# A change to a kernel

A Trainium2 kernel in raw Bass. Each change is traced through the code before it is run; then its result is given, and at the end why.

## The inputs

The reference program's inputs, by name, type and shape:

~~~text
x: float32 [4, 128, 64, 160]
L0_conv_w1: float32 [128, 128]
L0_conv_b1: float32 [128]
L0_conv_g1: float32 [128]
L0_conv_be1: float32 [128]
L0_conv_m1: float32 [128]
L0_conv_v1: float32 [128]
L0_conv_off_w: float32 [27, 256, 3, 3]
L0_conv_off_b: float32 [27]
L0_conv_dcn_w: float32 [128, 128, 3, 3]
L0_conv_dcn_b: float32 [128]
L0_conv_g2: float32 [128]
L0_conv_be2: float32 [128]
L0_conv_m2: float32 [128]
L0_conv_v2: float32 [128]
L1_conv_kernel_td: float32 [128, 1, 9, 128]
L1_conv_kernel_dt: float32 [128, 1, 9, 128]
L1_conv_kernel_lr: float32 [128, 1, 9, 128]
L1_conv_kernel_rl: float32 [128, 1, 9, 128]
~~~

## The kernel

This version passes the check below. Parts that the changes do not touch are left out, as marked.

~~~python
from contextlib import ExitStack
import numpy as np
import concourse.bass as bass
from concourse import mybir
F32 = mybir.dt.float32
F32R = mybir.dt.float32r
I32 = mybir.dt.int32
U32 = mybir.dt.uint32
ALU = mybir.AluOpType
ACT = mybir.ActivationFunctionType
B, C, H, W = 4, 128, 64, 160
WP = W + 2
P = 128
PIX = H * WP
TILES = PIX // P
GROUPS = TILES // 3
GW = 3 * P
TAPS = 9
TG = 24
FLIP = TG * 512
FEAT = (H + 2) * WP + 2
FRONT = WP + 1
NTR = FRONT + FLIP
BACKS = (0, WP, 1, WP + 1)
N_EDGE = 40
CH = 27
BR = 4
BANDS = H // BR
SH, SW = H + 8, W + 8
# ... lines 30 to 37 stand in the diff
    c[:, at:at + P] = np.eye(P, dtype=np.float32)
    at += P
    c[:, at:at + P] = np.kron(np.eye(32), np.full((4, 4), 0.25)).astype(np.float32)
    at += P
    pos = np.arange(TILES)[None, :] * P + np.arange(P)[:, None]
    c[:, at:at + 2 * TILES] = np.stack([pos // WP, pos % WP], -1).reshape(P, -1)
    at += 2 * TILES
    tap = np.arange(TAPS)
# ... lines 46 to 55 stand in the diff
              for n, rows in enumerate((NTR, NTR, 2 * NTR))]
    table_of = [(tables[0], 0), (tables[1], 0), (tables[2], 0), (tables[2], NTR)]
    x_pos = nc.dram_tensor("x_pos", (P, B * PIX), F32, kind="Internal").ap()
    feat_pos = nc.dram_tensor("feat_pos", (P, B * PIX), F32, kind="Internal").ap()
    mid_pos = nc.dram_tensor("mid_pos", (P, B * PIX), F32, kind="Internal").ap()
    wts_d = nc.dram_tensor("wts_d", (P, B * TILES * TAPS * 4), F32, kind="Internal").ap()
    idx_d = nc.dram_tensor("idx_d", (P, B * TILES * TAPS), U32, kind="Internal").ap()
    mid_img = mid_pos.rearrange("p (b h w) -> p b h w", b=B, w=WP)
    with ExitStack() as ctx:
        def sb(name, shape, dt=F32):
            return ctx.enter_context(nc.sbuf_tensor(name, shape, dt))
        def sem(name):
            return ctx.enter_context(nc.semaphore(name))
        cst = sb("cst", [P, N_CONST])
        prm = sb("prm", [P, 10])
        w1_sb = sb("w1_sb", [P, C])
        offw_sb = sb("offw_sb", [P, 6, 96])
        offb_sb = sb("offb_sb", [P, CH])
        dcn_sb = sb("dcn_sb", [P, TAPS, C])
        bn = sb("bn", [P, 8])
        at = 0
        ident = cst[:, at:at + P]
        at += P
        avg4 = cst[:, at:at + P]
        at += P
        yx_of = cst[:, at:at + 2 * TILES].rearrange("p (t v) -> p t v", v=2)
        at += 2 * TILES
# ... lines 83 to 90 stand in the diff
        dev = sb("dev", [P, 4])
        norm = sb("norm", [P, 2, 2])
        SHARED = CH * 149 + GW + 2 + 2048
        arena = sb("arena", [P, FLIP + FEAT + SHARED])
        def carve(start):
            at = [start]
            def part(n):
                a = arena[:, at[0]:at[0] + n]
                at[0] += n
                assert at[0] <= FLIP + FEAT + SHARED
                return a
            return part
        part = carve(0)
        flip = part(FLIP)
        feat = part(FEAT)
        raw = part(4 * BR * WP).rearrange("p (s r w) -> p s r w", s=4, w=WP)
        fband = part(2 * BR * W).rearrange("p (s r w) -> p s r w", s=2, w=W)
        part = carve(FLIP + FEAT)
        ysb = part(GW + 2)
        off = part(CH * 27).rearrange("p (t o) -> p t o", o=27)
        pyx = part(CH * 18)
        fl_f = part(CH * 18)
        gt = part(CH * 18)
        mask = part(CH * 9)
        wa, wb = gt[:, 0:CH * 9], gt[:, CH * 9:CH * 18]
        wout = part(CH * 36)
        ridx = part(CH * 9)
        stage = part(2 * 512).rearrange("p (s n) -> p s n", s=2)
        tband = part(2 * 512).rearrange("p (s t c) -> p s t c", s=2, c=C)
        part = carve(0)
        state = part(2 * SH * SW).rearrange("p (b h w) -> p b h w", b=2, w=SW)
        wstage = part(TAPS * C)
        xres_flat = part(2 * XR * W)
        xres = xres_flat.rearrange("p (s r w) -> p s r w", s=2, w=W)
        fl_i = sb("fl_i", [P, CH * 18], I32)
        iout = sb("iout", [P, CH * 9], U32)
        wcol = (wstage, xres_flat[:, 0:TAPS * C])
        sw_hi = sb("sw_hi", [P, TAPS, C], F32R)
        sw_lo = sb("sw_lo", [P, TAPS, C], F32R)
        row_hi = sb("row_hi", [P, 2, SW], F32R)
        row_lo = sb("row_lo", [P, 2, SW], F32R)
        col = sb("col", [P, 2, 2, SH])
        corners = sb("corners", [P, 3, TAPS, 4 * C])
        wts = sb("wts", [P, 3, TAPS, 4])
        idx = sb("idx", [P, 3, TAPS], U32)
        res = sb("res", [P, 3, 2, P])
        pre = sb("pre", [P, 3, P])
        mid = sb("mid", [P, 3, P])
        samp = sb("samp", [P, 3, 3, P])
# ... lines 140 to 143 left out
        pa = bank("pa", [P, 512])
        pb = bank("pb", [P, 512])
        pl = bank("pl", [P, 512])
        pc = bank("pc", [P, 512])
        const_in = sem("const_in")
# ... lines 149 to 161 left out
        flipped = sem("flipped")
        feat_mm = sem("feat_mm")
        feat_done = sem("feat_done")
        feat_saved = sem("feat_saved")
        staged = sem("staged")
        turned = sem("turned")
        tband_ready = sem("tband_ready")
        edge_saved = sem("edge_saved")
# ... lines 170 to 176 stand in the diff
        wout_ready = sem("wout_ready")
        wout_saved = sem("wout_saved")
        iout_saved = sem("iout_saved")
        wts_in = [sem(f"wts_in{s}") for s in range(3)]
        idx_in = [sem(f"idx_in{s}") for s in range(3)]
        res_in = [sem(f"res_in{s}") for s in range(3)]
        fetched = [sem(f"fetched{s}") for s in range(3)]
        fetch_begun = sem("fetch_begun")
        scaled = sem("scaled")
        blended = sem("blended")
# ... lines 187 to 209 left out
        V_STEPS, H_STEPS = H - 1, W - 1
        NXR = H // XR
        LAST = B * GROUPS
        def before(g, j):
            return (g, j - 1) if j else (g - 1, 2)
        def program(e, loop):
            def alone(parts):
                for _, part in parts:
                    part()
            def group(g, items=([], [], []), first=False, hooks=((), (), ())):
                for j in range(3):
                    e.tile(g, j, first and j == 0, first, hooks[j], items[j])
            def later(parts):
                return [(at + 4.5, part) for at, part in parts]
# ... lines 224 to 242 left out
            def groups(g0, n, items):
                cuts = [0, *(g - g0 for g in (GROUPS, 2 * GROUPS) if g0 < g < g0 + n), n]
                for start, stop in zip(cuts, cuts[1:]):
                    if g0 + start == GROUPS:
# ... lines 247 to 251 left out
            def finish_first():
                for g in range(3):
                    group(g, three_offsets(0, 1, g), first=(g == 0))
# ... lines 255 to 310 left out
            for sweep in range(2):
                e.sweep_weights(0, sweep)
                with loop(0, 5) as i:
                    hooks = row_hooks(0, sweep, 10 * i, 10, 6)
                    for k in range(2):
                        group(2 * i + (g0 + k), hooks=hooks[3 * k:3 * k + 3])
                hooks = row_hooks(0, sweep, 50, V_STEPS - 50, 6)
                for k in range(2):
                    group(g0 + 10 + k, hooks=hooks[3 * k:3 * k + 3])
                g0 += 12
            e.turn_corner(0)
            for sweep in range(2, 4):
                e.sweep_weights(0, sweep)
                with loop(0, 12) as i:
                    group(i + g0, hooks=col_hooks(0, sweep, 12 * i, 12))
                group(g0 + 12, hooks=col_hooks(0, sweep, 144, H_STEPS - 144))
# ... lines 327 to 348 left out
            for sweep in range(2, 4):
                e.sweep_weights(1, sweep)
                with loop(0, H_STEPS // 2) as i:
                    for q in range(2):
                        e.col_step(1, sweep, 2 * i + q, (q + H_STEPS * sweep) % 2)
                e.col_step(1, sweep, H_STEPS - 1, (H_STEPS - 1 + H_STEPS * sweep) % 2)
            for im in range(2):
                e.sweep_end(1, im)
# ... lines 357 to 362 stand in the diff
            def no_parts(self, *a):
                return []
            start = end = begin = image_norm = save_feat = offsets_begin = nothing
            statistics = band_load = band = table_rows = offsets = state_stats = no_parts
            weights = save_weights = gate = tile = last_tile = sweep_clear = state_load = state_norm = nothing
            normalize_state = first_row = sweep_weights = row_step = row_rest = turn_corner = col_step = sweep_end = nothing
        def row_count(p, sweep, t):
            return t + (2 * p + sweep) * V_STEPS
        def col_count(p, sweep, t):
            return t + (2 * p + sweep - 2) * H_STEPS
        def row_at(sweep, t):
            return bass.ds(t + 5, 1) if sweep == 0 else bass.ds(t * -1 + (4 + H - 2), 1)
        def col_at(sweep, t):
            return bass.ds(t + 5, 1) if sweep == 2 else bass.ds(t * -1 + (4 + W - 2), 1)
        block = ctx.enter_context(nc.Block())
        @block.sync
# ... lines 379 to 385 stand in the diff
                        sp.sem_inc(count, 16 * FREE)
                    sp.dma_start(cst[:], consts).then_inc(const_in, 16)
                    sp.dma_start(prm[:], params).then_inc(const_in, 16)
                    sp.dma_start(w1_sb[:], w1t).then_inc(const_in, 16)
                    sp.dma_start(offw_sb[:], offw).then_inc(const_in, 16)
                    sp.dma_start(offb_sb[:], offb.partition_broadcast(P)).then_inc(const_in, 16)
                    sp.dma_start(dcn_sb[:], dcnw).then_inc(const_in, 16)
                    sp.wait_ge(zeroed, 1)
                    for corner, back in enumerate(BACKS):
                        for lo, hi in ((0, FRONT - back), (NTR - back, NTR)):
                            for r in range(lo, hi, P):
                                n = min(P, hi - r)
                                for rows, row0 in table_of:
                                    sp.dma_start(rows[row0 + r:row0 + r + n, corner * C:(corner + 1) * C],
                                                 tband[0:n, 0, 0]).then_inc(edge_saved, 16)
                def gate(self, b, c):
                    sp.wait_ge(wout_saved, 16 * (3 * b + c + 1))
                    sp.wait_ge(iout_saved, 16 * (3 * b + c + 1))
                    sp.wait_ge(feat_saved, 16 * (b + 1))
                    for s in range(4):
                        sp.wait_ge(raw_saved[s], 64 * (b + 1) + 16 * FREE)
                def store_mid(self, g, j):
                    sp.wait_ge(mid_ready, 3 * g + (j + 1))
                    sp.dma_start(mid_pos[:, bass.ds(g * GW + j * P, P)], mid[:, j, :]).then_inc(mid_saved[j], 16)
                def tile(self, g, j, first, first_group, hooks, items):
                    if not first_group:
                        sp.wait_ge(blended, 81 * g + 27 * (j - 2))
                    sp.dma_start(wts[:, j], wts_d[:, bass.ds(g * 108 + j * 36, 36)].rearrange("p (k c) -> p k c", c=4)).then_inc(wts_in[j], 16)
                    if not first_group:
                        sp.wait_ge(fetched[j], 144 * g)
                    sp.dma_start(idx[:, j], idx_d[:, bass.ds(g * 27 + j * 9, 9)]).then_inc(idx_in[j], 16)
                    if not first_group:
                        self.store_mid(g - 1, j)
                    sp.dma_start(res[:, j, 0, :], feat_pos[:, bass.ds(g * GW + j * P, P)]).then_inc(res_in[j], 16)
                    sp.dma_start(res[:, j, 1, :], x_pos[:, bass.ds(g * GW + j * P, P)]).then_inc(res_in[j], 16)
# ... lines 421 to 423 left out
                def sweep_weights(self, p, sweep):
                    sp.wait_ge(pads_zero, 1)
                    if sweep < 2:
                        sp.wait_ge(wstage_split, 2 * (2 * p + sweep))
                    if sweep == 0 and p:
                        sp.wait_ge(col_mm, H_STEPS * 2 * p)
                    if sweep == 2:
                        sp.wait_ge(wstage_split, 2 * (2 * p + 2))
                    if sweep == 3 and p:
                        for s in range(2):
                            sp.wait_ge(out_saved[s], 16 * (NXR * p + FREE))
                    if sweep == 3:
                        sp.dma_start(wcol[1], sweepw[:, sweep]).then_inc(wleft_in, 16)
                    else:
                        sp.dma_start(wstage, sweepw[:, sweep]).then_inc(wstage_in, 16)
                def sweep_end(self, p, im):
                    sp.wait_ge(col_mm, 2 * H_STEPS * (p + 1))
                    with sp.Fori(0, NXR // 2) as i:
                        for s in range(2):
                            sp.wait_ge(out_saved[s], 16 * i + 16 * ((NXR // 2) * (2 * p + im) + FREE))
                            sp.dma_start(xres[:, s], mid_img[:, 2 * p + im, bass.ds((2 * i + s) * XR, XR), 0:W]).then_inc(xres_in[s], 16)
                def end(self):
                    for s in range(2):
                        sp.wait_ge(out_saved[s], 16 * ((NXR // 2) * B + FREE))
            program(Loads(), sp.Fori)
        @block.gpsimd
        def _(pool):
            class Gathers(Idle):
                def start(self):
                    pool.memset(flip, 0.0).then_inc(flip_zero, 1)
                def gate(self, b, c):
# ... lines 455 to 457 left out
                    for s in range(2):
                        pool.wait_ge(tband_saved[s], 64 * (TG // 2) * (b + 1 if b < 2 else B) + 16 * FREE)
                def tile(self, g, j, first, first_group, hooks, items):
# ... lines 461 to 463 left out
                    pool.sem_inc(fetch_begun, 1)
                    for k in range(TAPS):
                        pool.indirect_dma_start(
                            out=corners[:, j, k, :], out_offset=None, in_=self.table,
                            in_offset=bass.IndirectOffsetOnAxis(ap=idx[:, j, k:k + 1], axis=0)).then_inc(fetched[j], 16)
            program(Gathers(), pool.Fori)
        @block.tensor
        def _(pe):
            def group_average(n):
                for k in range(2):
                    pe.wait_ge(stat_step, 5 * n + 1 + 2 * k)
                    src = mv[:, 0:1] if k == 0 else dev[:, 1:2]
                    pe.matmul(pa[:, k:k + 1], avg4, src, start=True, stop=True).then_inc(avg_mm, 1)
            def turn(g, j, u, first):
                pe.wait_ge(blended, 81 * g + (27 * j + 9 * (u + 1)))
                if not first:
                    pe.wait_ge(samp_ready, 9 * g + (3 * j + u - 2))
                for k in range(3):
                    mm = pe.transpose(pt[u][:, k * P:(k + 1) * P], corners[:, j, 3 * u + k, 0:C], ident)
                mm.then_inc(pt_mm, 1)
            def product(g, j, u):
# ... lines 485 to 487 left out
                for k in range(3):
                    mm = pe.matmul(pacc[:, 0:P], dcn_sb[:, 3 * u + k, :], samp[:, u, k, :],
                                   start=(u == 0 and k == 0), stop=(u == 2 and k == 2))
                mm.then_inc(acc_mm, 1)
            class Products(Idle):
                def start(self):
                    pe.wait_ge(const_in, 96)
                def image_norm(self, b):
                    pe.wait_ge(off_done, GROUPS * b + FREE)
# ... lines 497 to 499 left out
                def band(self, b, i, q):
                    def products(s):
                        n = 4 * i + (BANDS * b + 2 * q + s)
                        pe.wait_ge(f_ready, n + 1)
                        pe.wait_ge(feat_done, n + FREE)
                        for h, ps in enumerate((pa, pb)):
                            mm = pe.matmul(ps[:, 0:2 * W], w1_sb[:], fband[:, s, 2 * h:2 * h + 2, :], start=True, stop=True)
                        mm.then_inc(feat_mm, 1)
                    return [(1.8, lambda: products(0)), (3.2, lambda: products(1))]
                def save_feat(self, b):
                    pe.wait_ge(feat_done, BANDS * (b + 1) + FREE)
                def table_rows(self, b, m):
                    def turn_rows(s, ps):
                        pe.wait_ge(staged, 2 * m + (TG * b + s + 1))
                        pe.wait_ge(tband_ready, 2 * m + (TG * b + s + 1))
                        for t in range(4):
                            mm = pe.transpose(ps[:, t * P:(t + 1) * P], stage[:, s, t * P:(t + 1) * P], ident)
                        mm.then_inc(turned, 1)
                    return [(1.2, lambda: turn_rows(0, pl)), (2.2, lambda: turn_rows(1, pc))]
                def offsets(self, b, c, i):
                    n = i + (GROUPS * b + 9 * c)
                    def convolve():
                        pe.wait_ge(y_ready, n + FREE)
                        for k in range(6):
                            src = (flip, feat)[k // 3]
# ... lines 525 to 539 stand in the diff
                        (0.5, lambda: product(*before(g, j), 1)),
                        (1.5, lambda: product(*before(g, j), 2))]
                    own = [(2.9, lambda: turn(g, j, 0, first)), (5.9, lambda: turn(g, j, 1, first)),
                           (6.5, lambda: product(g, j, 0))]
                    spots = hook_spots(len(hooks))
                    ahead = [(spots[i - 1] + 0.1 if i else -1.0,
                              lambda i=i: hooks[i][0]()) for i in range(len(hooks))]
                    for _, piece in sorted(lag + own + ahead + items, key=lambda at: at[0]):
                        piece()
# ... lines 549 to 552 left out
                def state_norm(self, p, im):
                    pe.wait_ge(off_done, GROUPS * B + FREE)
# ... lines 555 to 563 left out
                def row_step(self, p, sweep, t, par):
                    n = row_count(p, sweep, t)
                    pe.wait_ge(row_hi_ready, n + (p + 1))
                    for part in range(3):
                        if part == 2:
                            pe.wait_ge(row_lo_ready, n + (p + 1))
                        for k in range(TAPS):
                            mm = pe.matmul((pl, pc)[par][:, 0:2 * W], (sw_lo if part == 1 else sw_hi)[:, k, :],
                                           (row_lo if part == 2 else row_hi)[:, :, k:k + W],
                                           start=(part == 0 and k == 0), stop=(part == 2 and k == TAPS - 1))
                    mm.then_inc(row_mm, 1)
                def col_step(self, p, sweep, t, par):
                    n = col_count(p, sweep, t)
                    pe.wait_ge(col_ready, n + (p + 1))
                    for k in range(TAPS):
                        mm = pe.matmul(pl[:, 0:2 * H], wcol[sweep - 2].rearrange("p (k o) -> p k o", o=C)[:, k, :], col[:, par, :, k:k + H],
                                       start=(k == 0), stop=(k == TAPS - 1))
                    mm.then_inc(col_mm, 1)
            program(Products(), pe.Fori)
        @block.scalar
        def _(act):
# ... lines 585 to 596 stand in the diff
                if not first:
                    act.wait_ge(acc_mm, 9 * g + (3 * j + u - 2))
                act.copy(samp[:, u].rearrange("p k n -> p (k n)"), pt[u][:, 0:3 * P]).then_inc(samp_ready, 1)
            def normalize(g, j):
                act.wait_ge(acc_mm, 9 * g + (3 * j + 3))
                if not (isinstance(g, int) and g == 0):
                    act.wait_ge(mid_ready, 3 * g + (j - 2))
                act.activation(pre[:, j], pacc[:, 0:P], ACT.Identity, bias=c2, scale=inv2).then_inc(pre_ready, 1)
            class Activations(Idle):
# ... lines 606 to 614 left out
                def load(self, b, at, q, second):
                    if second:
                        for s in range(2):
                            act.wait_ge(raw_saved[2 * q + s], 16 * at + 16 * (4 * b + FREE))
                    else:
                        act.wait_ge(raw_used, 4 * at + (16 * b + 2 * q + 1))
                    for s in range(2):
                        rows = bass.ds(at * 16 + (8 * q + 4 * s), BR)
# ... lines 623 to 630 left out
                def image_norm(self, b):
# ... lines 632 to 634 left out
                    act.wait_ge(conv_mm, GROUPS * b)
# ... lines 636 to 644 left out
                def band(self, b, i, q):
                    def normalize_bands():
                        for s in range(2):
# ... lines 648 to 651 left out
                            act.activation(fband[:, s], raw[:, slot, :, 0:W], ACT.Identity, bias=norm[:, 0, 1:2],
                                           scale=norm[:, 0, 0:1]).then_inc(f_ready, 1)
                        for s in range(2):
                            slot = 2 * q + s
                            act.wait_ge(f_ready, 4 * i + (BANDS * b + 2 * q + s + 1))
                            act.dma_start(x_pos[:, bass.ds(i * 16 * WP + (b * PIX + (8 * q + 4 * s) * WP), BR * WP)],
                                          raw[:, slot].rearrange("p r w -> p (r w)")).then_inc(raw_saved[slot], 16)
                    def keep_feat(s):
                        act.wait_ge(feat_mm, 4 * i + (BANDS * b + 2 * q + s + 1))
                        for h, ps in enumerate((pa, pb)):
                            rows = feat[:, bass.ds((i * 16 + (8 * q + 4 * s + 2 * h + 1)) * WP, 2 * WP)].rearrange("p (r w) -> p r w", w=WP)
                            op = act.activation(rows[:, :, 1:1 + W], ps[:, 0:2 * W].rearrange("p (r w) -> p r w", w=W),
                                                ACT.Identity, bias=c1, scale=inv1)
                        op.then_inc(feat_done, 1)
                    return [(0.5, normalize_bands), (2.6, lambda: keep_feat(0)), (4.0, lambda: keep_feat(1))]
                def save_feat(self, b):
                    act.wait_ge(feat_done, BANDS * (b + 1) + FREE)
                    act.dma_start(feat_pos[:, b * PIX:(b + 1) * PIX], feat[:, WP + 1:WP + 1 + PIX]).then_inc(feat_saved, 16)
                    for s in range(2):
                        act.wait_ge(tband_saved[s], 64 * (TG // 2) * b + 16 * FREE)
                def table_rows(self, b, m):
                    def keep_rows(s, ps):
                        act.wait_ge(turned, 2 * m + (TG * b + s + 3))
                        act.wait_ge(tband_saved[s], 64 * m + (64 * (TG // 2) * b + 16 * FREE))
                        act.copy(tband[:, s].rearrange("p t c -> p (t c)"), ps[:, 0:512]).then_inc(tband_ready, 1)
                    def store_rows(s):
                        act.wait_ge(tband_ready, 2 * m + (TG * b + s + 3))
                        for corner, back in enumerate(BACKS):
                            table, row0 = table_of[b]
                            rows = table[bass.ds(m * 1024 + (row0 + FRONT - back + 512 * s), 512), corner * C:(corner + 1) * C]
                            act.dma_start(rows.rearrange("(t p) c -> p t c", p=P), tband[:, s]).then_inc(tband_saved[s], 16)
                    return [(1.6, lambda: keep_rows(0, pl)), (2.7, lambda: keep_rows(1, pc)),
                            (2.8, lambda: store_rows(0)), (3.6, lambda: store_rows(1))]
                def offsets(self, b, c, i):
# ... lines 686 to 692 stand in the diff
                    for s in range(4):
                        act.wait_ge(raw_saved[s], 64 * (b + 1) + 16 * FREE)
                def weights(self, b, c):
                    act.wait_ge(off_done, GROUPS * b + 9 * (c + 1) + FREE)
                    act.wait_ge(calc, 14 * (3 * b + c))
                    act.activation(mask.rearrange("p (t k) -> p t k", k=9), off[:, :, 18:27], ACT.Sigmoid).then_inc(mask_ready, 1)
                def save_weights(self, b, c):
                    act.wait_ge(wout_ready, 2 * (3 * b + c + 1))
                    t0 = b * TILES + c * CH
                    act.dma_start(wts_d[:, t0 * 36:(t0 + CH) * 36], wout).then_inc(wout_saved, 16)
# ... lines 703 to 709 stand in the diff
                                   (2.5, lambda: normalize(*before(g, j)))]
                    spots = hook_spots(len(hooks))
                    pieces += [(spots[i] + 0.1, hooks[i][0]) for i in range(len(hooks))] + items
                    for _, piece in sorted(pieces, key=lambda at: at[0]):
                        piece()
                def last_tile(self):
                    keep_samples(LAST - 1, 2, 2, False)
                    normalize(LAST - 1, 2)
                def state_load(self, p, im):
# ... lines 719 to 721 left out
                    for j in range(3):
                        act.wait_ge(mid_saved[j], 16 * (GROUPS * (2 * p + im + 1) + FREE))
# ... lines 724 to 726 left out
                def normalize_state(self, p, im, k):
                    if im == 0:
                        act.wait_ge(norm_ready, B + 2 * p + 1)
                        rows = state[:, im, 4 + k * H // 4:4 + (k + 1) * H // 4, 4:4 + W]
                        act.activation(rows, rows, ACT.Identity, bias=norm[:, im, 1:2], scale=norm[:, im, 0:1]).then_inc(state_norm, 1)
                def col_step(self, p, sweep, t, par):
                    n = col_count(p, sweep, t)
                    act.wait_ge(col_ready, n + (p + 2))
                    act.copy(state[:, :, 4:4 + H, col_at(sweep, t)].rearrange("p b h w -> p b (h w)"),
                             col[:, 1 - par, :, 4:4 + H]).then_inc(col_kept, 1)
                def sweep_end(self, p, im):
                    with act.Fori(0, NXR // 2) as i:
                        for s in range(2):
                            act.wait_ge(out_ready, 2 * i + (NXR * (2 * p + im) + s + 1))
                            act.dma_start(out[2 * p + im, :, bass.ds((2 * i + s) * XR, XR), :], xres[:, s]).then_inc(out_saved[s], 16)
            program(Activations(), act.Fori)
        @block.vector
        def _(dve):
            def group_norm(n, im):
# ... lines 746 to 749 left out
                dve.tensor_tensor(dev[:, 0:1], mv[:, 0:1], pa[:, 0:1], ALU.subtract).then_inc(stat_step, 1)
                dve.wait_ge(stat_step, s0 + 2)
                dve.scalar_tensor_tensor(out=dev[:, 1:2], in0=dev[:, 0:1], scalar=dev[:, 0:1], in1=mv[:, 1:2],
                                         op0=ALU.mult, op1=ALU.add).then_inc(stat_step, 1)
                dve.wait_ge(avg_mm, 2 * n + 2)
                dve.tensor_scalar(dev[:, 2:3], pa[:, 1:2], EPS, None, ALU.add).then_inc(stat_step, 1)
# ... lines 756 to 758 left out
                dve.scalar_tensor_tensor(out=norm[:, im, 1:2], in0=pa[:, 0:1], scalar=-1.0, in1=norm[:, im, 0:1],
                                         op0=ALU.mult, op1=ALU.mult).then_inc(norm_ready, 1)
            def rows_and_weights(b, c):
# ... lines 762 to 766 left out
                t3 = lambda a: a.rearrange("p (t k) -> p t k", t=CH)
                yx = pyx.rearrange("p (m v) -> p m v", v=2)
                link(dve.tensor_tensor(pyx.rearrange("p (t k v) -> p t k v", t=CH, v=2),
                                       off[:, :, 0:18].rearrange("p t (k v) -> p t k v", v=2),
                                       yx_of[:, c * CH:(c + 1) * CH, :].unsqueeze(2).to_broadcast([P, CH, TAPS, 2]), ALU.add))
                link(dve.tensor_tensor(t3(pyx), t3(pyx), tap_yx.unsqueeze(1).to_broadcast([P, CH, 18]), ALU.add))
                link(dve.scalar_tensor_tensor(out=yx, in0=yx, scalar=-1.0,
                                              in1=last_yx.unsqueeze(1).to_broadcast([P, CH * TAPS, 2]),
# ... lines 775 to 781 left out
                link(dve.scalar_tensor_tensor(out=ridx, in0=fl[:, :, 0], scalar=float(WP), in1=fl[:, :, 1],
                                              op0=ALU.mult, op1=ALU.add))
                n = 3 * b + c
                dve.wait_ge(iout_saved, 16 * n)
                dve.tensor_scalar(iout[:], ridx, float(table_of[b][1] + FRONT + WP + 1), None, ALU.add).then_inc(wout_ready, 1)
# ... lines 787 to 793 left out
                link(dve.tensor_tensor(wq[:, :, 1], yx[:, :, 0], wb, ALU.mult))
                dve.tensor_tensor(wq[:, :, 0], wb, wq[:, :, 1], ALU.subtract).then_inc(wout_ready, 1)
                dve.wait_ge(wout_ready, 2 * (n + 1))
                dve.sem_inc(calc, 1)
            def finish_tile(g, j):
                dve.wait_ge(pre_ready, 3 * g + (j + 1))
                dve.wait_ge(res_in[j], 32 * g + 32)
                dve.tensor_tensor(pre[:, j], pre[:, j], res[:, j, 0], ALU.add).then_inc(pre_sum, 1)
                dve.wait_ge(pre_sum, 3 * g + (j + 1))
# ... lines 803 to 809 stand in the diff
                    tap = corners[:, j, 3 * u + k, :]
                    dve.scalar_tensor_tensor(out=tap[:, 0:C], in0=tap[:, c * C:(c + 1) * C],
                                             scalar=wts[:, j, 3 * u + k, c:c + 1], in1=tap[:, 0:C],
                                             op0=ALU.mult, op1=ALU.add).then_inc(blended, 1)
            class Vectors(Idle):
                def start(self):
                    dve.memset(arena[:, FLIP + FEAT:FLIP + FEAT + SHARED], 0.0).then_inc(zeroed, 1)
                    dve.sem_inc(raw_used, 3)
                    dve.sem_inc(flipped, 2)
                    dve.sem_inc(turned, 2)
                    dve.wait_ge(const_in, 96)
                    pr = prm[:].rearrange("p (l v) -> p l v", v=5)
                    dve.tensor_scalar(bn[:, 0:2], pr[:, :, 4], EPS, None, ALU.add).then_inc(bn_step, 1)
# ... lines 823 to 828 left out
                    for l in range(2):
                        op = dve.scalar_tensor_tensor(out=bn[:, 4 + l:5 + l], in0=bn[:, 6 + l:7 + l], scalar=bn[:, 2 + l:3 + l],
                                                      in1=pr[:, l, 2:3], op0=ALU.mult, op1=ALU.add)
# ... lines 832 to 835 left out
                    dve.sem_inc(col_kept, 2)
                def statistics(self, b, i, q):
                    def band_stats(s):
                        dve.wait_ge(raw_in[2 * (q % 2) + s], 32 * i + 16 * (8 * b + q // 2 + 1))
                        for h in range(2):
                            op = dve.bn_stats(stat[:, bass.ds(16 * i + (4 * q + 2 * s + h), 1), :].rearrange("p a s -> p (a s)"),
# ... lines 842 to 844 left out
                def image_norm(self, b):
                    dve.wait_ge(raw_used, 16 * (b + 1) + 3)
                    group_norm(b, 0)
                    dve.wait_ge(conv_mm, GROUPS * b)
# ... lines 849 to 851 left out
                def band(self, b, i, q):
                    def flip_band(s):
                        dve.wait_ge(f_ready, 4 * i + (BANDS * b + 2 * q + s + 1))
                        rows = flip[:, bass.ds((i * 16 + (8 * q + 4 * s + 1)) * WP, BR * WP)].rearrange("p (r w) -> p r w", w=WP)
                        dve.tensor_copy(rows[:, :, 1:1 + W], fband[:, s, :, ::-1]).then_inc(flipped, 1)
                    return [(1.5, lambda: flip_band(0)), (3.5, lambda: flip_band(1))]
                def save_feat(self, b):
                    dve.wait_ge(flipped, 2 + BANDS * (b + 1))
                def table_rows(self, b, m):
                    def stage_rows(s):
                        dve.wait_ge(turned, 2 * m + (TG * b + s + 1))
# ... lines 863 to 873 stand in the diff
                    dve.wait_ge(feat_mm, BANDS * (b + 1))
                def weights(self, b, c):
                    dve.wait_ge(off_done, GROUPS * b + 9 * (c + 1) + FREE)
                    rows_and_weights(b, c)
                def tile(self, g, j, first, first_group, hooks, items):
                    spots = hook_spots(len(hooks))
                    for phase in range(9):
                        u, c = phase // 3, phase % 3 + 1
                        for i, spot in enumerate(spots):
                            if spot == phase:
# ... lines 884 to 890 stand in the diff
                        for at, part in items:
                            if phase <= at < phase + 1:
                                part()
                    if not first:
                        finish_tile(*before(g, j))
                    for at, part in items:
                        if at >= 9:
                            part()
                def last_tile(self):
                    finish_tile(LAST - 1, 2)
                def sweep_clear(self):
                    dve.wait_ge(conv_mm, GROUPS * B)
                    dve.wait_ge(feat_saved, 16 * B)
                    dve.wait_ge(wout_saved, 48 * B)
                    for s in range(2):
                        dve.wait_ge(tband_saved[s], 64 * (TG // 2) * B + 16 * FREE)
                    dve.wait_ge(edges_zero, 3)
                    for im in range(2):
                        for rows in (slice(0, 4), slice(4 + H, SH)):
                            dve.memset(state[:, im, rows, :], 0.0)
                        for cols in (slice(0, 4), slice(4 + W, SW)):
# ... lines 912 to 921 left out
                def normalize_state(self, p, im, k):
                    if im == 1:
                        dve.wait_ge(norm_ready, B + 2 * p + 2)
                        rows = state[:, im, 4 + k * H // 4:4 + (k + 1) * H // 4, 4:4 + W]
                        dve.tensor_scalar(rows, rows, norm[:, 1, 0:1], norm[:, 1, 1:2], ALU.mult, ALU.add).then_inc(state_norm, 1)
# ... lines 927 to 938 left out
                def sweep_weights(self, p, sweep):
# ... lines 940 to 945 left out
                    taps = wstage.rearrange("p (k o) -> p k o", o=C)
                    dve.tensor_copy(sw_hi[:], taps).then_inc(wstage_split, 1)
                    dve.wait_ge(wstage_split, 2 * w + 1)
                    dve.tensor_tensor(sw_lo[:], taps, sw_hi[:].bitcast(F32), ALU.subtract).then_inc(wstage_split, 1)
                def new_row(self, out, sweep, t, par):
                    row = state[:, :, row_at(sweep, t), 4:4 + W].rearrange("p b h w -> p b (h w)")
                    return dve.scalar_tensor_tensor(out=row if out is None else out, in0=(pl, pc)[par][:, 0:2 * W].rearrange("p (b w) -> p b w", b=2),
                                                    scalar=0.0, in1=row, op0=ALU.max, op1=ALU.add)
# ... lines 954 to 968 left out
                def col_step(self, p, sweep, t, par):
# ... lines 970 to 973 left out
                    dve.scalar_tensor_tensor(out=col[:, 1 - par, :, 4:4 + H], in0=pl[:, 0:2 * H].rearrange("p (b h) -> p b h", b=2),
                                             scalar=0.0, in1=old, op0=ALU.max, op1=ALU.add).then_inc(col_ready, 1)
                def sweep_end(self, p, im):
                    dve.wait_ge(col_kept, 2 * H_STEPS * (p + 1) + 2)
                    with dve.Fori(0, NXR // 2) as i:
                        for s in range(2):
                            dve.wait_ge(xres_in[s], 16 * i + 16 * ((NXR // 2) * (2 * p + im) + 1))
                            dve.tensor_tensor(xres[:, s], xres[:, s], state[:, im, bass.ds((2 * i + s) * XR + 4, XR), 4:4 + W],
                                              ALU.add).then_inc(out_ready, 1)
            program(Vectors(), dve.Fori)
def kernel(x, L0_conv_w1, L0_conv_b1, L0_conv_g1, L0_conv_be1, L0_conv_m1, L0_conv_v1, L0_conv_off_w, L0_conv_off_b,
           L0_conv_dcn_w, L0_conv_dcn_b, L0_conv_g2, L0_conv_be2, L0_conv_m2, L0_conv_v2, L1_conv_kernel_td,
           L1_conv_kernel_dt, L1_conv_kernel_lr, L1_conv_kernel_rl):
    import concourse.bacc as bacc
    from concourse.bass_utils import run_bass_kernel_spmd
    offw = np.zeros((C, 2, 3, 3, 32), np.float32)
    offw[..., :CH] = np.asarray(L0_conv_off_w).reshape(CH, 2, C, 3, 3).transpose(2, 1, 3, 4, 0)
    arrays = {
        "x": np.asarray(x),
        "consts": shape_constants(),
        "params": np.stack([np.asarray(a) for a in (
            L0_conv_b1, L0_conv_g1, L0_conv_be1, L0_conv_m1, L0_conv_v1,
            L0_conv_dcn_b, L0_conv_g2, L0_conv_be2, L0_conv_m2, L0_conv_v2)], 1),
        "w1t": np.asarray(L0_conv_w1).T,
        "offw": offw.reshape(C, 6, 96),
        "offb": np.asarray(L0_conv_off_b),
        "dcnw": np.asarray(L0_conv_dcn_w).reshape(C, C, TAPS).transpose(1, 2, 0),
        "sweepw": np.stack([np.asarray(a)[:, 0].transpose(2, 1, 0) for a in (
            L1_conv_kernel_td, L1_conv_kernel_dt, L1_conv_kernel_lr, L1_conv_kernel_rl)], 1),
    }
    nc = bacc.Bacc("TRN2", target_bir_lowering=False, num_devices=1)
    args, ins = [], {}
    for name, a in arrays.items():
        a = np.ascontiguousarray(a)
        ins[f"in_{name}"] = a
        args.append(nc.dram_tensor(f"in_{name}", a.shape, mybir.dt.from_np(a.dtype), kind="ExternalInput").ap())
    args.append(nc.dram_tensor("out_0", (B, C, H, W), F32, kind="ExternalOutput").ap())
    build(nc, *args)
    r = run_bass_kernel_spmd(nc, [ins], core_ids=[0])
    return np.asarray(r.results[0]["out_0"])
~~~

## The check

Each version is built for the chip and then run in the instruction-level simulator with its race detector on. The run must end, and the outputs must be finite and agree with the reference within bounds. A version can fail by a data race, a semaphore race, a deadlock, NaN or inf, wrong values, a read of memory that it has not written, or a refusal by the build. The simulator fills memory that was never written with NaN and refuses most reads of bytes that still belong to an earlier tile.

## Change 1, to the kernel above

~~~diff
--- before.py
+++ after.py
@@ -30,8 +30,11 @@
 XR = 8
 FREE = 1
 EPS = 1e-5
-N_CONST = P + P + 2 * TILES + 2 * TAPS + 2 + 3 * CH
+N_CONST = P + P + 2 * TILES + 2 * TAPS + 2
 assert PIX % P == 0 and TILES % 3 == 0 and TILES % CH == 0
+TAP_ORDER = [(0, 0), (0, 1), (0, 2), (1, 0), (1, 1), (1, 2), (2, 2), (2, 1), (2, 0)]
+def tap_at(kx, t):
+    return (CH * t, 3 * CH + 32 + (32 + CH) * t, 416 + 32 * t)[kx]
 def shape_constants():
     c = np.zeros((P, N_CONST), np.float32)
     at = 0
@@ -46,10 +49,6 @@
     c[:, at:at + 2 * TAPS] = np.stack([tap // 3 - 1, tap % 3 - 1], -1).reshape(-1)
     at += 2 * TAPS
     c[:, at:at + 2] = [H, W]
-    at += 2
-    for kx in range(3):
-        for o in range(CH):
-            c[32 * kx + o, at + CH * kx + o] = 1.0
     return c
 def build(nc, x, consts, params, w1t, offw, offb, dcnw, sweepw, out):
     tables = [nc.dram_tensor(f"table{n}", (rows, 4 * C), F32, kind="Internal").ap()
@@ -83,8 +82,6 @@
         tap_yx = cst[:, at:at + 2 * TAPS]
         at += 2 * TAPS
         last_yx = cst[:, at:at + 2]
-        at += 2
-        select = cst[0:96, at:at + 3 * CH].rearrange("p (a o) -> p a o", a=3)
         inv1, inv2, c1, c2 = (bn[:, k:k + 1] for k in (2, 3, 4, 5))
         stat = sb("stat", [P, 2 * BANDS, 6])
         mv = sb("mv", [P, 2])
@@ -170,7 +167,8 @@
         tband_saved = [sem(f"tband_saved{s}") for s in range(2)]
         conv_mm = sem("conv_mm")
         y_ready = sem("y_ready")
-        sel_mm = sem("sel_mm")
+        taps_mm = sem("taps_mm")
+        off_sum = sem("off_sum")
         off_done = sem("off_done")
         mask_ready = sem("mask_ready")
         calc = sem("calc")
@@ -357,6 +355,8 @@
             e.end()
         def hook_spots(n):
             return [4] if n == 1 else [9 * (i + 1) // n - 1 for i in range(n)]
+        def beside_rows(hooks):
+            return 1 <= len(hooks) <= 3
         class Idle:
             def nothing(self, *a):
                 pass
@@ -379,7 +379,7 @@
         def _(sp):
             class Loads(Idle):
                 def start(self):
-                    for count in (feat_done, y_ready, off_done, sel_mm):
+                    for count in (feat_done, y_ready, off_done, taps_mm):
                         sp.sem_inc(count, FREE)
                     sp.sem_inc(tband_ready, 2)
                     for count in (*raw_saved, *tband_saved, *out_saved, *mid_saved):
@@ -525,15 +525,14 @@
                             mm = pe.matmul(pa[0:96, 0:GW + 2], offw_sb[:, k, :], src[:, bass.ds(i * GW + (9 * c * GW + (k % 3) * WP), GW + 2)],
                                            start=(k == 0), stop=(k == 5))
                         mm.then_inc(conv_mm, 1)
-                    def add_taps():
+                    def turn_taps():
                         pe.wait_ge(y_ready, n + (1 + FREE))
                         pe.wait_ge(off_done, n + FREE)
-                        for t in range(3):
-                            for kx in range(3):
-                                mm = pe.matmul(pb[:, t * CH:(t + 1) * CH], ysb[0:96, t * P + kx:t * P + kx + P], select[:, kx, :],
-                                               start=(kx == 0), stop=(kx == 2))
-                        mm.then_inc(sel_mm, 1)
-                    return [(-0.4, convolve), (3.4, add_taps)]
+                        for kx, t in TAP_ORDER:
+                            to = tap_at(kx, t) - 32 * kx
+                            mm = pe.transpose(pb[:, to:to + 96], ysb[0:96, t * P + kx:t * P + kx + P], ident[0:96, 0:96])
+                        mm.then_inc(taps_mm, 1)
+                    return [(-0.4, convolve), (3.4, turn_taps)]
                 def tile(self, g, j, first, first_group, hooks, items):
                     lag = [] if first else [
                         (-0.5, lambda: turn(*before(g, j), 2, first_group and j == 1)),
@@ -585,12 +584,14 @@
             def root(n):
                 act.wait_ge(stat_step, 5 * n + 4)
                 act.activation(dev[:, 3:4], dev[:, 2:3], ACT.Sqrt).then_inc(std_done, 1)
-            def scale_corner(g, j, u):
+            def scale_corner(g, j, u, paired=False):
                 if u == 0:
                     act.wait_ge(wts_in[j], 16 * g + 16)
                     act.wait_ge(fetched[j], 144 * g + 144)
                 for k in range(3 * u, 3 * u + 3):
-                    op = act.activation(corners[:, j, k, 0:C], corners[:, j, k, 0:C], ACT.Copy, scale=wts[:, j, k, 0:1])
+                    for c in range(2 if paired else 1):
+                        corner = corners[:, j, k, c * C:(c + 1) * C]
+                        op = act.activation(corner, corner, ACT.Copy, scale=wts[:, j, k, c:c + 1])
                 op.then_inc(scaled, 1)
             def keep_samples(g, j, u, first):
                 act.wait_ge(pt_mm, 9 * g + (3 * j + u + 1))
@@ -686,7 +687,7 @@
                     n = i + (GROUPS * b + 9 * c)
                     def keep_taps():
                         act.wait_ge(conv_mm, n + 1)
-                        act.wait_ge(sel_mm, n + FREE)
+                        act.wait_ge(taps_mm, n + FREE)
                         act.copy(ysb[0:96, :], pa[0:96, 0:GW + 2]).then_inc(y_ready, 1)
                     return [(2.2, keep_taps)]
                 def offsets_begin(self, b):
@@ -703,7 +704,7 @@
                     act.dma_start(idx_d[:, t0 * 9:(t0 + CH) * 9], iout[:]).then_inc(iout_saved, 16)
                 def tile(self, g, j, first, first_group, hooks, items):
                     pieces = [(-1, lambda: scale_corner(g, j, 0)), (0.3, lambda: scale_corner(g, j, 1)),
-                              (0.4, lambda: scale_corner(g, j, 2)), (3.5, lambda: keep_samples(g, j, 0, first)),
+                              (2.6 if beside_rows(hooks) else 0.4, lambda: scale_corner(g, j, 2, beside_rows(hooks))), (3.5, lambda: keep_samples(g, j, 0, first)),
                               (6.4, lambda: keep_samples(g, j, 1, first))]
                     if not first:
                         pieces += [(-0.2, lambda: keep_samples(*before(g, j), 2, first_group and j == 1)),
@@ -803,7 +804,11 @@
                 dve.wait_ge(mid_saved[j], 16 * g + 16 * FREE)
                 dve.scalar_tensor_tensor(out=mid[:, j], in0=pre[:, j], scalar=0.0, in1=res[:, j, 1],
                                          op0=ALU.max, op1=ALU.add).then_inc(mid_ready, 1)
-            def blend(g, j, u, c):
+            def blend(g, j, u, c, paired):
+                if c == 1 and paired:
+                    taps = corners[:, j, 3 * u:3 * u + 3, :]
+                    dve.tensor_tensor(taps[:, :, 0:C], taps[:, :, 0:C], taps[:, :, C:2 * C], ALU.add).then_inc(blended, 3)
+                    return
                 for k in range(3):
                     if c > 1:
                         dve.wait_ge(blended, 81 * g + (27 * j + 9 * u + 3 * (c - 2) + k + 1))
@@ -863,11 +868,18 @@
                         dve.tensor_copy(stage[:, s, :], flip[:, bass.ds(m * 1024 + s * 512, 512)]).then_inc(staged, 1)
                     return [(0.1, lambda: stage_rows(0)), (1.1, lambda: stage_rows(1))]
                 def offsets(self, b, c, i):
-                    def add_bias():
-                        dve.wait_ge(sel_mm, i + (GROUPS * b + 9 * c + 1 + FREE))
-                        dve.tensor_tensor(off[:, bass.ds(3 * i, 3), :], pb[:, 0:3 * CH].rearrange("p (t o) -> p t o", t=3),
-                                          offb_sb[:].unsqueeze(1).to_broadcast([P, 3, CH]), ALU.add).then_inc(off_done, 1)
-                    return [(9, add_bias)]
+                    def add_taps():
+                        dve.wait_ge(taps_mm, i + (GROUPS * b + 9 * c + 1 + FREE))
+                        n = i + (GROUPS * b + 9 * c)
+                        for kx in range(3):
+                            if kx:
+                                dve.wait_ge(off_sum, 2 * n + kx)
+                            step = tap_at(kx, 1) - tap_at(kx, 0)
+                            taps = pb[:, tap_at(kx, 0):tap_at(kx, 0) + 3 * step].rearrange("p (t s) -> p t s", s=step)[:, :, 0:CH]
+                            out = off[:, bass.ds(3 * i, 3), :]
+                            dve.tensor_tensor(out, taps, out if kx else offb_sb[:].unsqueeze(1).to_broadcast([P, 3, CH]),
+                                              ALU.add).then_inc(off_done if kx == 2 else off_sum, 1)
+                    return [(9, add_taps)]
                 def offsets_begin(self, b):
                     for s in range(4):
                         dve.wait_ge(raw_saved[s], 64 * (b + 1) + 16 * FREE)
@@ -884,7 +896,7 @@
                                 hooks[i][0]()
                         if c == 1:
                             dve.wait_ge(scaled, 9 * g + (3 * j + u + 1))
-                        blend(g, j, u, c)
+                        blend(g, j, u, c, u == 2 and beside_rows(hooks))
                         for i, spot in enumerate(spots):
                             if spot == phase:
                                 hooks[i][1]()
~~~

### Trace

1. Hunks in the diff's order.
   - `N_CONST` loses `3 * CH`; `TAP_ORDER` and `tap_at` appear, and the `select` fill and view go.
   - Semaphore `sel_mm` becomes `taps_mm`; `off_sum` is added; SP primes `taps_mm` with `FREE`.
   - `beside_rows(hooks)` is true for 1 to 3 hooks.
   - PE: nine select matmuls into `pb[:, 0:81]` become nine transposes, 96 columns wide, into `pb`.
   - ACT: `scale_corner` can scale corners 0 and 1; u = 2 then moves from 0.4 to 2.6. `keep_taps` waits on `taps_mm`.
   - DVE: `blend` gets a paired form incrementing `blended` by 3; `add_bias` becomes three chained adds.

2. Constants. `last_yx` was followed only by `select`. The new width is 128 + 128 + 162 + 18 + 2, and both the fill and the views stop there. `ident[0:96, 0:96]` is an identity from the `np.eye(P)` block, loaded before PE passes `const_in` 96. Closed.

3. Do the overlapping transposes destroy taps already placed? `to = tap_at - 32*kx`, and row 32*kx + o lands in column tap_at + o.
   - kx 0: writes [0,96), [27,123), [54,150); wanted [0,27), [27,54), [54,81).
   - kx 1: tap_at 113, 172, 231; writes [81,177), [140,236), [199,295); wanted [113,140), [172,199), [231,258). Each write starts at or after the end of the previous wanted block.
   - kx 2, order t = 2, 1, 0: writes [416,512), [384,480), [352,448); wanted [480,507), [448,475), [416,443). Going down, 480 and 448 bound the writes above the wanted blocks.

   The last column is 511, inside the bank. The order does its job, provided that writes land in order; the Trainium skill's PSUM page says MATMULs start and complete in program order.

4. Could a transpose accumulate onto an overlapping one? `turn` already sends fp32 transposes repeatedly to the same `pt[u]` columns and needs replacement there, so the same call overwrites. Bits cleared elsewhere in the bank leave data intact, and `keep_samples` already reads three regions transposed in sequence.

5. Operand legality. The input is `ysb[0:96, 128t+kx : +128]`, at most to 256 + 2 + 128 = 386 = GW + 2, all copied by ACT. The output is 128 partitions by 96 fp32 at 4-byte offsets, and the identity is 96 by 96. Rows 27 to 31 of each 32 come from zero-padded `offw` columns, hence written and finite. No fault.

6. DVE views: kx 0 has step 27, columns 0:81; kx 1 step 59, 113:290; kx 2 step 32, 416:512. Each is cut to 27 columns. `tensor_tensor` has one PSUM input and one SBUF input. kx 0 adds the bias, and kx 1 and 2 add `out` in place, so the sum is the bias plus three taps, as before.

7. The chain by numbers. For n = 0, kx 0 raises `off_sum` to 1, kx 1 waits 1 and raises it to 2, kx 2 waits 2 and raises `off_done`. For n = 50: waits 101 and 102, after 100 from earlier trips. For n = 107: waits 215 and 216, the final value. Only DVE increments it, so each wait identifies one add.

8. Reuse of `pb` and `ysb`. PE waits `off_done` n + FREE, which implies the previous kx 2 add, itself behind kx 0 and kx 1. `keep_taps` waits `taps_mm` n + FREE; the increment sits on the last transpose. `pb` is now touched across the bank, so could another user overlap? `band` uses `pb[:, 0:320]`, and PE's `image_norm` waits `off_done` GROUPS*b + FREE before the next image; `products` is followed by `feat_done` through `save_feat` before the offsets. `row_step` uses `pl` and `pc`. No overlap remains.

9. Paired form: which tiles? Row loops give 10 steps over 6 tiles, and the tail gives 13 over 6, so about 1 to 3 per tile. Column loops give 4 or 5 per tile, so stay unpaired. The split helper's lines are left out; both ACT and DVE nevertheless evaluate the same predicate on the same tile's hooks, so they agree. On ACT the u = 2 flag equals DVE's `u == 2 and beside_rows(hooks)`.

10. Data. ACT multiplies taps 6 to 8, corners 0 and 1, by their weights; `scaled` rises on the sixth activation. DVE waits `scaled` 9g + 3j + 3, then adds columns C:2C to 0:C over [128, 3, 128]. Phases c = 2, 3 are unchanged. The weighted sum is the same up to rounding.

11. Does an increment of 3 fit? At g = 60, j = 1, u = 2 the base is 4860 + 27 + 18 = 4905; paired gives 4908. The c = 2 waits are 4906, 4907 and 4908, all met only by that add. Then 4911 and 4914 = 81g + 27j + 27, which `turn` expects. Is 3 legal on a compute instruction? The Trainium skill's overview says compute semaphores go by 1; the printed code elsewhere uses only 1 on compute instructions. That leaves a small doubt about the builder, but nothing printed shows a refusal of another value.

12. Early reload of `wts` or `corners`? SP reloads slot j at `blended` 81g + 27(j-2), after the slot's previous tile is fully blended; that DVE work followed `scaled`, so ACT's additional reads are finished. Pool's exact waits are left out; the new reads and writes all precede the final blends that PE's turn needs.

13. Does 2.6 make a cycle? ACT then passes `normalize` (2.5), needing the previous product at PE 1.5, fed by `keep_samples` at -0.2. DVE phases 0 to 5 need only u = 0 and 1. PE's hook at 2.1 waits on DVE phase 2, its hook at 5.1 on phase 5. DVE needs the moved scale at phase 6, and ACT reaches it before its 3.5 wait. ACT has no printed `row_step`. No cycle.

14. Weighing. The riskiest new accesses are the overlapping transposes, closed by `TAP_ORDER` with in-order matmul completion and the `off_done` wait. The increment of 3 keeps a slight chance of a build refusal. The forecast is a pass.

Verdict before the run: it passes the check (chance of passing: 85 in 100).

### Result

The version passed the check.

## Why change 1 passed

A near version failed with a data race:

~~~text
PsumBankConflict: PSUM bank conflict (core 0): PE WRITE(pb) and the earlier PE WRITE(pb) both use PSUM bank 5, partitions 0-31, and nothing orders them: the earlier instruction is PE instruction #49 and engine PE is only synchronized with PE instructions through #48. PSUM collision: two Tensor Engine matmuls from different row tiles (stationary operands at SBUF partitions 0 and 32, tiling mode 32x128) write the same PSUM bank quadrant (partitions 0-127 and 0-127) without ordering. The PE array runs different row tiles of one tiling mode concurrently; on trn2 this is NRT error 1004 (PSUM_COLLISION) at 4 or more fp32 columns per matmul and silently wrong sums at 1-2 columns.
[cut]
~~~

From that version to this one (the hunks that bear on the fault; 11 others are left out):

~~~diff
--- before.py
+++ after.py
@@ -33,4 +33,7 @@
 N_CONST = P + P + 2 * TILES + 2 * TAPS + 2
 assert PIX % P == 0 and TILES % 3 == 0 and TILES % CH == 0
+TAP_ORDER = [(0, 0), (0, 1), (0, 2), (1, 0), (1, 1), (1, 2), (2, 2), (2, 1), (2, 0)]
+def tap_at(kx, t):
+    return (CH * t, 3 * CH + 32 + (32 + CH) * t, 416 + 32 * t)[kx]
 def shape_constants():
     c = np.zeros((P, N_CONST), np.float32)
@@ -524,10 +529,7 @@
                         pe.wait_ge(y_ready, n + (1 + FREE))
                         pe.wait_ge(off_done, n + FREE)
-                        pe.sem_inc(turn_begun, 1)
-                        for t in range(3):
-                            for kx in range(3):
-                                part = slice(32 * kx, 32 * kx + CH)
-                                mm = pe.transpose(pb[:, (3 * t + kx) * CH:(3 * t + kx + 1) * CH],
-                                                  ysb[part, t * P + kx:t * P + kx + P], ident[part, part])
+                        for kx, t in TAP_ORDER:
+                            to = tap_at(kx, t) - 32 * kx
+                            mm = pe.transpose(pb[:, to:to + 96], ysb[0:96, t * P + kx:t * P + kx + P], ident[0:96, 0:96])
                         mm.then_inc(taps_mm, 1)
                     return [(-0.4, convolve), (3.4, turn_taps)]
@@ -863,6 +871,13 @@
                     def add_taps():
                         dve.wait_ge(taps_mm, i + (GROUPS * b + 9 * c + 1 + FREE))
-                        dve.tensor_reduce(off[:, bass.ds(3 * i, 3), :], pb[:, 0:9 * CH].rearrange("p (t k o) -> p t o k", t=3, k=3),
-                                          mybir.AxisListType.X, ALU.add).then_inc(off_done, 1)
+                        n = i + (GROUPS * b + 9 * c)
+                        for kx in range(3):
+                            if kx:
+                                dve.wait_ge(off_sum, 2 * n + kx)
+                            step = tap_at(kx, 1) - tap_at(kx, 0)
+                            taps = pb[:, tap_at(kx, 0):tap_at(kx, 0) + 3 * step].rearrange("p (t s) -> p t s", s=step)[:, :, 0:CH]
+                            out = off[:, bass.ds(3 * i, 3), :]
+                            dve.tensor_tensor(out, taps, out if kx else offb_sb[:].unsqueeze(1).to_broadcast([P, 3, CH]),
+                                              ALU.add).then_inc(off_done if kx == 2 else off_sum, 1)
                     return [(9, add_taps)]
                 def offsets_begin(self, b):
~~~

The riskiest place is the set of nine PE transposes into the single bank of `pb`. The Trainium skill's PSUM page says matmuls start and complete in program order, but it also says different row tiles may not access one bank at the same time. The near version read `ysb[part, ...]` and `ident[part, part]` with `part = slice(32 * kx, 32 * kx + CH)`. Its stationary operands thus began at partitions 0, 32 and 64, with 27 rows each. The message reports the first pair, starts 0 and 32 in mode 32x128, both writing `pb`, with PE instruction #49 unordered. The kx 0 and kx 1 transposes of t = 0 are the likely pair.

The passing line reads `ysb[0:96, t * P + kx:t * P + kx + P]` with `ident[0:96, 0:96]`. Every operand starts at partition 0, so all nine share one row tile and queue order suffices.

The cost is 96 output columns per transpose, of which 27 are wanted. `TAP_ORDER` and `tap_at` keep later writes off the kept blocks: kx 0 keeps 0 to 81 and kx 1 writes from 81. For kx 2 the descending writes end at 480 and 448, where kept blocks begin.

The trace in hindsight. The forecast was right. Step 3 decided it with the column ranges, which recount correctly up to column 511. Its appeal to program order was incomplete: the same skill page excepts different row tiles, and no step asked at which partition each operand starts. Step 5 printed `ysb[0:96, ...]`, the fact that closes this, without using it. 

The pass settles step 11's doubt for build and simulator: `then_inc(blended, 3)` is accepted, and the waits 4906 to 4908 are met. Running it on a chip was not run. Step 9 leaned on the left-out hook split, and step 12 on left-out Pool waits.

To carry over. When a change sends several PE transposes or matmuls into one PSUM bank, compare the start partitions of their stationary operands before relying on queue order. If their outputs overlap, also recount which columns each later write covers.
